# A change to a kernel

A Trainium2 kernel in Tile. Each change is traced through the code before it is run; then its result is given, and at the end why.

## The inputs

From the reference program:

~~~python
kernel_name = 'mk_adaln_d2_jaxref_r8_4d150e'
~~~

The reference program's inputs, by name, type and shape:

~~~text
L0_attn_x: float32 [4, 1024, 128]
L0_attn_qkv_w: float32 [384, 128]
L0_attn_out_w: float32 [128, 128]
L0_attn_out_b: float32 [128]
L0_ffn_router_w: float32 [8, 128]
L0_ffn_expert_w1: float32 [8, 512, 128]
L0_ffn_expert_b1: float32 [8, 512]
L0_ffn_expert_w2: float32 [8, 128, 512]
L0_ffn_expert_b2: float32 [8, 128]
L0_c: float32 [4, 128]
L0_wmod: float32 [128, 768]
L1_attn_in_proj_w: float32 [384, 128]
L1_attn_in_proj_b: float32 [384]
L1_attn_out_proj_w: float32 [128, 128]
L1_attn_out_proj_b: float32 [128]
L1_attn_Qp_w: float32 [64, 128]
L1_attn_Qp_b: float32 [64]
L1_attn_Kp_w: float32 [64, 128]
L1_attn_Kp_b: float32 [64]
L1_attn_Vp_w: float32 [128, 128]
L1_attn_Vp_b: float32 [128]
L1_attn_lam: float32 []
L1_attn_ff1_w: float32 [512, 128]
L1_attn_ff1_b: float32 [512]
L1_attn_ff2_w: float32 [128, 512]
L1_attn_ff2_b: float32 [128]
L1_attn_ln1_g: float32 [128]
L1_attn_ln1_b: float32 [128]
L1_attn_ln2_g: float32 [128]
L1_attn_ln2_b: float32 [128]
L1_ffn_Wr: float32 [128, 8]
L1_ffn_W1: float32 [8, 128, 512]
L1_ffn_b1: float32 [8, 512]
L1_ffn_W2: float32 [8, 512, 128]
L1_ffn_b2: float32 [8, 128]
L1_c: float32 [4, 128]
L1_wmod: float32 [128, 768]
~~~

## The kernel

This version passes the check below. Parts that the changes do not touch are left out, as marked.

~~~python
import math
from contextlib import ExitStack
import concourse.bass as bass
import concourse.tile as tile
from concourse import mybir
from concourse.masks import make_causal_mask, make_identity, make_upper_triangular
from concourse._compat import with_exitstack
F32 = mybir.dt.float32
AF = mybir.ActivationFunctionType
ALU = mybir.AluOpType
AX = mybir.AxisListType
PSUM = bass.MemoryType.PSUM
P = 128
B, T, C = 4, 1024, 128
NT = T // P
NH = T // 512
E, FF, NK = 8, 512, 4
H, DH, R = 16, 8, 64
G = 4
KK = int(T * 0.2)
# ... lines 21 to 27 left out
SEEK, AIM, DEV = 5, KK - 8, 0.8532
MID = float(T - (AIM + KK))
WIDE, STAY = 0.5, 0.85
ROWS = ["out_b", "vp_b", "ff2_b", "ln1_g", "ln1_b", "ln2_g", "ln2_b"]
@with_exitstack
def kernel_body(ctx: ExitStack, tc: tile.TileContext, a: dict, out: bass.AP):
    nc = tc.nc
    const = ctx.enter_context(tc.tile_pool(name="const", bufs=1))
    small = ctx.enter_context(tc.tile_pool(name="small", bufs=2))
# ... lines 37 to 95 left out
    place = const.tile([P, 4, 8], F32, name="place")
# ... lines 97 to 99 left out
    for l in range(2):
        base.append(const.tile([P, E], F32, name=f"base{l}"))
# ... lines 102 to 107 left out
    flags = const.tile([P, 2, B, NT], F32, name="flags")
# ... lines 109 to 122 left out
    with tc.tile_pool(name="mod", bufs=2) as mp, tc.tile_pool(
# ... lines 124 to 177 left out
    def normalized(dst, src, name):
        n = src.shape[1]
        st = small.tile([P, n, 6], F32, tag="ln_st", name=f"st_{name}")
        mv = small.tile([P, n, 2], F32, tag="ln_mv", name=f"mv_{name}")
# ... lines 182 to 187 left out
        rs = small.tile([P, n], F32, tag="ln_rs", name=f"rs_{name}")
# ... lines 189 to 196 left out
    def transposed(dst, src, ps, name, scale=None, shift=None):
        for h in range(NH):
            pt = ps.tile([P, 4, P], F32, tag="ms", name=f"pt_{name}{h}")
# ... lines 200 to 207 left out
    def route(l, b, hT, wgt, wgtT, pool, ps, places=None):
        pl = ps.tile([P, NT, E], F32, tag="ms", name=f"pl{l}{b}")
# ... lines 210 to 213 left out
        def new(tag, shape):
            return pool.tile(shape, F32, tag=tag, name=f"{tag}_{l}{b}")
# ... lines 216 to 224 left out
        ex = new("r_ex", [P, NT, E])
# ... lines 226 to 228 left out
        top = new("r_top", [P, NT, 8])
# ... lines 230 to 255 left out
            pp = ps.tile([P, NT, E], F32, tag="ms", name=f"pp{b}")
# ... lines 257 to 263 left out
        if places is not None:
# ... lines 265 to 273 left out
            at = new("r_at", [P, NT, 2])
# ... lines 275 to 277 left out
            nc.vector.tensor_tensor(lg, lg, wide(at[:, :, 0]), ALU.is_equal)
            nc.vector.tensor_tensor(lg, lg, wgt, ALU.mult)
            nc.vector.tensor_reduce(both[:, :, 0], lg, AX.X, ALU.add)
            nc.vector.tensor_reduce(both[:, :, 1], wgt, AX.X, ALU.add)
            nc.vector.tensor_tensor(both[:, :, 1], both[:, :, 1], both[:, :, 0], ALU.subtract)
            nc.vector.tensor_scalar(into, at, 1.0, None, ALU.subtract)
            nc.vector.tensor_scalar(
                outof, at, float(E * PLACES[l]), 1.0, ALU.min, ALU.subtract
            )
            if l == 0:
                nc.vector.tensor_reduce(flags[:, 1, b, :], full, AX.X, ALU.max)
            return
        for h in range(NH):
            pw = ps.tile([P, 4, P], F32, tag="ms", name=f"pw{l}{b}{h}")
# ... lines 292 to 296 left out
    def experts(l, w1, w2, act, run=""):
        with tc.tile_pool(name=f"ffn{l}{run}", bufs=2) as fp, tc.tile_pool(
            name=f"ffn_ps{l}{run}", bufs=2, space=PSUM
        ) as ps, tc.tile_pool(name=f"ffn_ps1{l}{run}", bufs=1, space=PSUM) as ps1:
            hTs, wgts, wgtTs = [], [], []
            for b in range(B):
                xn = fp.tile([P, NT, C], F32, tag="xn", name=f"xn{l}{b}")
                normalized(xn, x[:, b], f"f{l}{b}")
                hT = fp.tile([P, T], F32, tag="hT", bufs=B, name=f"hT{l}{b}")
                transposed(
                    hT, xn, ps, f"f{l}{b}",
                    scale=cols[l][:, 4, b : b + 1], shift=cols[l][:, 3, b : b + 1],
                )
                wgt = fp.tile([P, NT, E], F32, tag="wgt", bufs=B, name=f"wgt{l}{b}")
                wgtT = fp.tile([E, T], F32, tag="wgtT", bufs=B, name=f"wgtT{l}{b}")
                route(l, b, hT, wgt, wgtT, fp, ps)
                hTs.append(hT)
                wgts.append(wgt)
                wgtTs.append(wgtT)
            def up(b, h, e):
                hid = fp.tile([P, NK, 512], F32, tag="hid", bufs=3, name=f"hid{l}{b}{h}{e}")
                for k in range(NK):
# ... lines 319 to 323 left out
                    nc.scalar.activation(
                        hid[:, k, :], ph, act, bias=b1[l][:, e * NK + k : e * NK + k + 1]
                    )
                return hid
            def down(b, h, e, hid, acc):
                py = ps.tile([P, 4, C], F32, tag="py", name=f"py{l}{b}{h}{e}")
# ... lines 330 to 335 left out
                for i in range(4):
                    nc.vector.scalar_tensor_tensor(
                        acc[:, i, :], py[:, i, :], wgts[b][:, 4 * h + i, e : e + 1],
                        acc[:, i, :], ALU.mult, ALU.add,
# ... lines 340 to 361 left out
            for b in range(B):
                for h in range(NH):
# ... lines 364 to 373 left out
    def empty(l):
        for b in range(B):
            n = E * PLACES[l] * C // (P * 256)
            nc.sync.dma_start(
                out=sent[l][b].rearrange("(p n r) c -> p n (r c)", p=P, n=n),
                in_=zero.unsqueeze(1).to_broadcast([P, n, 256]),
            )
    def dispatched(l, b, fp, ps):
# ... lines 382 to 385 left out
        transposed(
            hT, xn, ps, f"f{l}{b}",
            scale=cols[l][:, 4, b : b + 1], shift=cols[l][:, 3, b : b + 1],
# ... lines 389 to 391 left out
        into = fp.tile([P, NT, 2], mybir.dt.int32, tag="into", name=f"into{l}{b}")
        outof = fp.tile([P, NT, 2], mybir.dt.int32, tag="outof", bufs=3, name=f"outof{l}{b}")
# ... lines 394 to 408 left out
    def worked(l, b, w1, w2, b2r, act, fp, ps):
# ... lines 410 to 412 left out
        def up(e):
# ... lines 414 to 418 left out
            pt = ps.tile([P, m, p], F32, tag="ms", name=f"ptg{l}{b}{e}")
# ... lines 420 to 422 left out
            nc.vector.tensor_scalar(
                hs, pt.rearrange("c m p -> c (m p)"), cols[l][:, 4, b : b + 1],
                cols[l][:, 3, b : b + 1], ALU.mult, ALU.add,
            )
            hid = fp.tile([P, NK, n], F32, tag="hid", name=f"hid{l}{b}{e}")
            for k in range(NK):
# ... lines 429 to 432 left out
                nc.scalar.activation(
                    hid[:, k, :], ph, act, bias=b1[l][:, e * NK + k : e * NK + k + 1]
                )
            hid_of[e] = hid
        def down(e):
            hid = hid_of.pop(e)
            py = ps.tile([P, m, C], F32, tag="ms", name=f"py{l}{b}{e}")
# ... lines 440 to 446 left out
            nc.vector.tensor_tensor(y[:p], py[:p], rows_of(b2r[:, e, :], m)[:p], ALU.add)
# ... lines 448 to 458 left out
    def gathered(l, b, fp):
        outof, both = told[l, b]
        for h in range(NH):
            acc = fp.tile([P, 4, C], F32, tag="acc", name=f"acc{l}{b}{h}")
            for i in range(4):
                ys = [fp.tile([P, C], F32, tag="ys", bufs=8, name=f"ys{l}{b}{h}{i}{k}") for k in range(2)]
                for k, y in enumerate(ys):
# ... lines 466 to 476 left out
                nc.vector.scalar_tensor_tensor(
                    acc[:, i, :], ys[1], both[:, 4 * h + i, 1:2], acc[:, i, :],
                    ALU.mult, ALU.add,
# ... lines 480 to 491 left out
    def run(*parts):
        for part in parts:
            for _ in part:
                pass
    def placed(l, act):
        with tc.tile_pool(name=f"w{l}", bufs=1) as wpool, tc.tile_pool(
            name=f"f{l}", bufs=2
        ) as fp, tc.tile_pool(name=f"f{l}_ps", bufs=4, space=PSUM) as ps:
            w1, w2 = expert_weights(l, wpool)
            b2r = wpool.tile([P, E, C], F32, name=f"b2r{l}")
            nc.scalar.dma_start(
                out=b2r,
                in_=a[f"b2_{l}"].rearrange("(o e) c -> o e c", o=1).to_broadcast([P, E, C]),
            )
            run(dispatched(l, 0, fp, ps))
            for b in range(B):
                if b + 1 < B:
# ... lines 509 to 512 left out
            run(gathered(l, B - 1, fp))
    empty(0)
    empty(1)
    with tc.tile_pool(name="a0", bufs=2) as ap, tc.tile_pool(
        name="a0_big", bufs=2, space=PSUM
    ) as psb, tc.tile_pool(name="a0_ps", bufs=2, space=PSUM) as ps:
        scale = 1.0 / math.sqrt(C)
        for b in range(B):
# ... lines 521 to 523 left out
            transposed(
                hT, xn, ps, f"a0{b}", scale=cols[0][:, 1, b : b + 1], shift=cols[0][:, 0, b : b + 1]
# ... lines 526 to 528 left out
            for s, dst in ((0, qT), (1, kT)):
                for h in range(NH):
                    cs = slice(h * 512, (h + 1) * 512)
                    pq = ps.tile([P, 512], F32, tag="ms", name="pq")
# ... lines 533 to 535 left out
                    nc.vector.tensor_copy(dst[:, cs], pq)
            v = ap.tile([P, NT, C], F32, name="v")
            for h in range(NH):
                pv = ps.tile([P, 4, C], F32, tag="ms", name="pv")
# ... lines 540 to 546 left out
            def scores(qt):
# ... lines 548 to 556 left out
                nm = small.tile([P, 1], F32, name="nm0")
                nc.vector.tensor_reduce(nm, pscr[:, :n], AX.X, ALU.max, negate=True)
                nms = small.tile([P, 1], F32, name="nms0")
                nc.vector.tensor_scalar_mul(nms, nm, scale)
                pr = ap.tile([P, T], F32, name="pr")
                z = small.tile([P, 1], F32, name="z0")
                nc.scalar.activation(
                    pr[:, :n], pscr[:, :n], AF.Exp, bias=nms, scale=scale, accum_out=z
                )
                rz = small.tile([P, 1], F32, name="rz0")
                nc.vector.reciprocal(rz, z)
                return qt, pr, rz
            def attend(qt, pr, rz):
# ... lines 570 to 579 left out
                pa = ps.tile([P, P], F32, tag="ms", name="pa")
# ... lines 581 to 586 left out
                po = ps.tile([P, C], F32, tag="ms", name="po")
                nc.tensor.matmul(po, lhsT=aT, rhs=out_w, start=True, stop=True)
                o = ap.tile([P, C], F32, name="o0")
                nc.vector.scalar_tensor_tensor(o, po, rz, row["out_b"], ALU.mult, ALU.add)
# ... lines 591 to 599 left out
    before = tc.dram_tile([B, P, NT * C], F32, name="before")
    for b in range(B):
        nc.sync.dma_start(out=before[b], in_=x[:, b].rearrange("p i c -> p (i c)"))
    placed(0, AF.Gelu)
    def attention(general):
        with tc.tile_pool(name=f"a1{general}", bufs=1) as ap, tc.tile_pool(
            name=f"a1w{general}", bufs=2
        ) as wp, tc.tile_pool(name=f"a1_big{general}", bufs=2, space=PSUM) as psb, tc.tile_pool(
            name=f"a1_st{general}", bufs=2, space=PSUM
        ) as pst, tc.tile_pool(name=f"a1_ps{general}", bufs=1, space=PSUM) as ps:
            rscale = 1.0 / math.sqrt(R)
            v_first = [ap.tile([P, H, 32], F32, name=f"v_first{i}") for i in range(2)]
            v_more = [ap.tile([P, NT - 1, H, DH + 1], F32, name=f"v_more{i}") for i in range(2)]
            sVs = [ap.tile([P, NT, C + 1], F32, name=f"sV{i}") for i in range(2)]
            nmw = [ap.tile([P, 4, 4, 32], F32, name=f"nmw{i}") for i in range(2)]
            for i in range(2):
                nc.gpsimd.memset(nmw[i], 0.0)
                nc.gpsimd.memset(v_first[i], 0.0)
                nc.gpsimd.memset(v_first[i][:, :, DH : DH + 1], 1.0)
                nc.gpsimd.memset(v_more[i][:, :, :, DH : DH + 1], 1.0)
# ... lines 620 to 624 left out
            st = {}
            def normal(dst, src, name):
                mv = small.tile([P, NT, 2], F32, tag=f"mv_{name[:2]}", name=f"mv_{name}")
                bn = small.tile([P, NT, 6], F32, tag=f"st_{name[:2]}", name=f"st_{name}")
                for i in range(NT):
                    nc.vector.bn_stats(bn[:, i, :], src[:, i, :])
                for i in range(NT):
                    nc.vector.bn_aggr(mv[:, i, :], bn[:, i, :])
                rs = small.tile([P, NT], F32, tag=f"rs_{name[:2]}", name=f"rs_{name}")
# ... lines 634 to 645 stand in the diff
                    for k in range(4):
                        nc.tensor.transpose(pt[:, k, :], src[:, 4 * h + k, :], ident)
                    nc.scalar.copy(dst[:, half(h)], pt.rearrange("p k t -> p (k t)"))
                    yield
            def project(b, g):
                hT = st[b]["hT"]
                qg = wp.tile([P, T], F32, tag="qg", name="qg")
                kg = wp.tile([P, T], F32, tag="kg", name="kg")
                for s, dst in ((0, qg), (1, kg)):
                    for h in range(NH):
                        pq = ps.tile([P, 512], F32, tag="ms", name="pqg")
# ... lines 657 to 659 left out
                        nc.scalar.activation(
                            dst[:, half(h)], pq, AF.Identity, bias=in_b[:, s, g : g + 1],
                            scale=1.0 if s else hscale,
                        )
                        yield
                st[b]["qk", g] = qg, kg
            def begin(b):
                o = st[b] = {}
                if b >= 2:
                    hurry(ends[b - 2])
                h_ = o["h_"] = ap.tile([P, NT, C], F32, tag="h_", bufs=2, name="h_")
                yield from normal(h_, x[:, b], f"a1{b}")
# ... lines 672 to 675 left out
                if b:
                    hurry(projects[b - 1, G - 1])
                hT = o["hT"] = ap.tile([P, T], F32, tag="hT1", name="hT1")
                yield from turned(hT, h_)
                for h in range(NH):
                    pv = ps.tile([P, 4, C], F32, tag="ms", name="pvh")
# ... lines 682 to 686 left out
                    pv = pv.rearrange("p k (n d) -> p k n d", d=DH)
                    vb = v_b[:, :, :DH].unsqueeze(1)
                    if h == 0:
                        nc.vector.tensor_tensor(
                            v_first[b % 2][:, :, :DH], pv[:, 0], v_b[:, :, :DH], ALU.add
                        )
                        nc.vector.tensor_tensor(
                            v_more[b % 2][:, :3, :, :DH], pv[:, 1:],
                            vb.to_broadcast([P, 3, H, DH]), ALU.add,
                        )
                    else:
                        nc.vector.tensor_tensor(
                            v_more[b % 2][:, 3:, :, :DH], pv,
                            vb.to_broadcast([P, 4, H, DH]), ALU.add,
# ... lines 701 to 707 stand in the diff
                    for h in range(NH):
                        pq = ps.tile([P, 512], F32, tag="ms", name="pq1")
                        nc.tensor.matmul(pq[:R], lhsT=w, rhs=hT[:, half(h)], start=True, stop=True)
                        nc.scalar.activation(dst[:, half(h)], pq[:R], AF.Identity, bias=bias)
                        yield
                for h in range(NH):
                    pv = ps.tile([P, 4, C], F32, tag="ms", name="pv1")
                    for k in range(4):
                        t0 = (4 * h + k) * P
                        nc.tensor.matmul(
                            pv[:, k, :], lhsT=hT[:, t0 : t0 + P], rhs=vp_w, start=True, stop=True
                        )
                    nc.vector.tensor_tensor(
                        sVs[b % 2][:, fours(h), :C], pv, rows_of(row["vp_b"], 4), ALU.add
# ... lines 722 to 727 stand in the diff
                hT, sQ = o["hT"], o["sQ"]
                pn = ps.tile([P, NT, R], F32, tag="ms", name="pkn")
                for i in range(NT):
                    nc.tensor.matmul(
# ... lines 732 to 738 stand in the diff
                nc.scalar.copy(kn[:, :, :R], pn)
                yield
                pg = ps.tile([R, R + 1], F32, tag="ms", name="pg")
                for i in range(NT):
                    nc.tensor.matmul(
                        pg, lhsT=kn[:, i, :R], rhs=kn[:, i, :], start=(i == 0),
                        stop=(i == NT - 1),
                    )
                gram = small.tile([R, R + 1], F32, name="gram", bufs=1)
                nc.vector.tensor_scalar_mul(gram, pg, 1.0 / T)
                kb = small.tile([R, 2], F32, name="kb", bufs=1)
# ... lines 750 to 756 stand in the diff
                        pu[:R], lhsT=gram[:, :R], rhs=sQ[:, half(h)], start=True, stop=True
                    )
                    nc.vector.tensor_tensor(prod[:, half(h)], pu[:R], sQ[:, half(h)], ALU.mult)
                    yield
                pe = ps.tile([P, NT, 3], F32, tag="ms", name="pe")
                for i in range(NT):
                    cs = slice(i * P, (i + 1) * P)
                    nc.tensor.matmul(
                        pe[:, i, 0:1], lhsT=prod[:, cs], rhs=ones[:R, 0:1], start=True, stop=True
# ... lines 766 to 769 left out
                mo = small.tile([P, NT, 3], F32, name="mo", bufs=1)
                nc.vector.tensor_copy(mo, pe)
                sd = small.tile([P, NT], F32, name="sd", bufs=1)
                nc.vector.tensor_tensor(sd, mo[:, :, 1], mo[:, :, 1], ALU.mult)
                nc.vector.tensor_tensor(sd, mo[:, :, 0], sd, ALU.subtract)
# ... lines 775 to 777 left out
                guess = o["guess"] = small.tile([P, NT, 3], F32, name="guess", bufs=2)
                nc.vector.scalar_tensor_tensor(
                    guess[:, :, 0], sd, DEV, mo[:, :, 2], ALU.mult, ALU.add
                )
                for k, w in ((1, -WIDE), (2, WIDE)):
                    nc.vector.tensor_scalar(
                        guess[:, :, k], sd, w * rscale, 1.0, ALU.mult, ALU.add
                    )
                yield
            def looked_at(b, qt, ex, z):
                o = st[b]
                pk = psb.tile([P, T], F32, tag="big", name="pk")
                for h in range(NH):
                    nc.tensor.matmul(
                        pk[:, half(h)], lhsT=o["sQ"][:, qt * P : (qt + 1) * P],
                        rhs=o["sK"][:, half(h)], start=True, stop=True,
                    )
                nm = small.tile([P, 1], F32, name="nm1")
                nc.vector.tensor_reduce(nm, pk, AX.X, ALU.max, negate=True)
                nms = small.tile([P, 1], F32, name="nms1")
                nc.vector.tensor_scalar_mul(nms, nm, rscale)
# ... lines 799 to 808 stand in the diff
                    for k in range(4):
                        cs = slice((4 * h + k) * P, (4 * h + k + 1) * P)
                        nc.tensor.transpose(pt[:, k, :], ex[:, cs], ident)
                    nc.scalar.copy(exT[:, fours(h), :], pt)
                    yield
                po = ps.tile([P, C + 1], F32, tag="ms", name="po1")
                for k in range(NT):
                    nc.tensor.matmul(
                        po, lhsT=exT[:, k, :], rhs=sVs[b % 2][:, k, :],
                        start=(k == 0), stop=(k == NT - 1),
                    )
                ro = small.tile([P, 1], F32, name="ro1")
                nc.vector.scalar_tensor_tensor(ro, z, 1e-9, po[:, C:], ALU.mult, ALU.add)
                nc.vector.reciprocal(ro, ro)
                nc.vector.tensor_mul(ro, ro, osig)
# ... lines 824 to 830 stand in the diff
                    looked_at(b, qt, ex, z)
                    if qt == NT - 1:
                        st[b]["seen"] = True
                    lf = rest_tile("lf")
                    nc.gpsimd.memset(lf[:, T:], -1.0)
                    yield
                    for done_ in range(0, KK, 8):
                        src = lf[:, :T] if done_ else ex
                        top = small.tile([P, 8], F32, name="top")
                        nc.vector.max(top, src)
                        n = min(8, KK - done_)
                        if n == 8:
                            nc.vector.match_replace(lf[:, :T], top, src, 0.0)
                        else:
                            nc.vector.memset(top[:, n:], -1.0)
                            nc.vector.match_replace(lf, top, lf, 0.0)
# ... lines 847 to 863 stand in the diff
                    nc.scalar.activation(
                        now[:, i, 0:1], guess[:, qt, 0:1], AF.Exp, bias=nms, scale=rscale
                    )
                    yield
                if four == NT // 4 - 1:
                    st[b]["seen"] = True
                fs = slice(4 * four, 4 * four + 4)
                for t, k, n in ((low, 1, MID - WIDE * 574.0), (high, 2, MID + WIDE * 574.0)):
                    nc.vector.tensor_tensor(
                        t[:, :, 0], now[:, :, 0], guess[:, fs, k], ALU.mult
                    )
# ... lines 875 to 954 stand in the diff
            def hurry(part):
                for _ in part:
                    pass
            def need(b, g):
                if ("qk", g) not in st[b]:
                    hurry(projects[b, g])
                return st[b]["qk", g]
            def shifted(b, g, h, mx):
                nw = nmw[(2 * g + h) % 2]
                nc.vector.tensor_reduce(nw[:, :, :, DH], mx, AX.X, ALU.max, negate=True)
                yield
                pt = ps.tile([P, 4, P], F32, tag="ms", name="ptm")
# ... lines 967 to 970 left out
                qa = wp.tile([P, 512], F32, name="qa")
                nc.vector.tensor_tensor(
                    qa, pt.rearrange("p q t -> p (q t)"), need(b, g)[0][:, half(h)], ALU.add
# ... lines 974 to 976 left out
            def maxima(b, g, h):
                if g == 0:
                    hurry(begins[b])
                qg, kg = need(b, g)
                mx = small.tile([P, 4, 4, 2], F32, name="mxh")
                for q in range(4):
                    t0 = (4 * h + q) * P
                    for kh in range(2):
                        for j0 in (2, 0):
# ... lines 986 to 992 left out
                            nc.vector.tensor_reduce(
                                mx[:, q, j0 : j0 + 2, kh], pm, AX.X, ALU.max
                            )
                            if (q, kh, j0) == (3, 1, 0):
                                shifts[b, g, h] = shifted(b, g, h, mx)
                                urgent.append(shifts[b, g, h])
                            yield
            def weighed(b, g, h, k, j):
                js = slice(32 * j, 32 * j + 32)
                pw = pst.tile([P, 512], F32, tag="st", name="pw")
                nc.tensor.matmul(
                    pw, lhsT=st[b]["qk", g][1][js, k * P : (k + 1) * P],
# ... lines 1005 to 1007 left out
            def values(b, g, h, k):
# ... lines 1009 to 1012 left out
                for j in range(4):
                    if k:
                        v = v_more[b % 2][:, k - 1, 4 * g + j, :]
                        to = pav[32 * j : 32 * j + DH + 1, :]
                    else:
                        v = v_first[b % 2][:, 4 * g + j, :]
                        to = pav[32 * j : 32 * j + 32, :]
                    nc.tensor.matmul(
                        to, lhsT=v, rhs=pr[:, j, :], start=(k == 0), stop=(k == NT - 1)
                    )
                if k == NT - 1:
                    raw = wp.tile([P, 512], F32, name="raw")
                    nc.scalar.copy(raw, pavs.pop((b, g, h)))
# ... lines 1026 to 1032 stand in the diff
                pr = pr.rearrange("p q (j d) -> p q j d", d=32)
                rden = small.tile([P, 4, 4, 1], F32, name="rden")
                nc.vector.reciprocal(rden, pr[:, :, :, DH : DH + 1])
                nc.vector.tensor_tensor(
                    st[b]["cn"][:, fours(h), g], pr[:, :, :, :DH],
                    rden.to_broadcast([P, 4, 4, DH]), ALU.mult,
                )
                yield
            def end(b):
                o = st[b]
                h_, sp = o["h_"], o["sp"]
                cn = o["cn"].rearrange("p i g j d -> p i (g j d)")
                nc.gpsimd.tensor_add(h_, h_, rows_of(o_b))
                nc.gpsimd.tensor_add(sp, sp, h_)
                ctxT = ap.tile([P, T], F32, tag="x1T", name="ctxT")
                yield from turned(ctxT, cn)
                for h in range(NH):
                    pdn = ps.tile([P, 4, C], F32, tag="ms", name="pdn")
# ... lines 1051 to 1056 left out
                    ss = sp[:, fours(h), :]
                    nc.vector.scalar_tensor_tensor(ss, pdn, sig, ss, ALU.mult, ALU.add)
                    yield
                x1 = h_
                yield from normal(x1, sp, f"l1{b}")
# ... lines 1062 to 1065 left out
                x1T = ap.tile([P, T], F32, tag="x1T", name="x1T")
                yield from turned(x1T, x1)
                nc.gpsimd.tensor_add(x1, x1, rows_of(row["ff2_b"]))
                for q in range(4):
                    hid = wp.tile([P, NK, 256], F32, name="hid1", bufs=1)
                    for k0 in range(0, NK, 2):
                        ph = ps.tile([P, 2, 256], F32, tag="ms", name="ph1")
                        for k in range(2):
                            nc.tensor.matmul(
                                ph[:, k, :], lhsT=ff1_w[:, (k0 + k) * P : (k0 + k + 1) * P],
                                rhs=x1T[:, q * 256 : (q + 1) * 256], start=True, stop=True,
                            )
                        for k in range(2):
                            nc.scalar.activation(
                                hid[:, k0 + k, :], ph[:, k, :], AF.Relu,
                                bias=ff1_b[:, k0 + k : k0 + k + 1],
                            )
                        yield
                    pf = ps.tile([P, 2, C], F32, tag="ms", name="pf")
# ... lines 1085 to 1090 left out
                    xs = x1[:, 2 * q : 2 * q + 2, :]
                    nc.vector.tensor_tensor(xs, pf, xs, ALU.add)
                    yield
                yield from normal(sp, x1, f"l2{b}")
                for t in (row["ln2_g"], row["ln2_b"], brow[1][:, b, 0, :]):
                    op = nc.gpsimd.tensor_add if t is row["ln2_b"] else nc.gpsimd.tensor_mul
                    op(sp, sp, rows_of(t))
# ... lines 1098 to 1119 stand in the diff
                    hurry(shifts[b, g, h])
                prs[b, g, h, k] = wp.tile([P, 4, 512], F32, name="prT")
                weighed(b, g, h, k, 0)
                weighed(b, g, h, k, 1)
                next(ahead, None)
# ... lines 1125 to 1131 stand in the diff
                    if next(urgent[0], 0) == 0:
                        urgent.pop(0)
                        if urgent and next(urgent[0], 0) == 0:
                            urgent.pop(0)
                elif g + 1 < G and 2 <= at % 16 <= 6:
                    next(projects[b, g + 1], None)
                weighed(b, g, h, k, 2)
                weighed(b, g, h, k, 3)
                next(ahead, None)
                if b:
                    next(ends[b - 1], None)
                if at >= 36 and b + 1 < B:
                    next(begins[b + 1], None)
                    if at < 48 and at % 2:
# ... lines 1146 to 1161 stand in the diff
    attention(0)
    placed(1, AF.Relu)
    again = const.tile([1, 1], mybir.dt.int32, name="again")
    with tc.tile_pool(name="fl", bufs=1) as fp, tc.tile_pool(
        name="fl_ps", bufs=1, space=PSUM
    ) as ps:
        worst = fp.tile([P, 1], F32, name="worst")
        nc.vector.tensor_reduce(worst, flags, AX.XYZ, ALU.max)
# ... lines 1170 to 1172 left out
        nc.vector.tensor_scalar(again, pf, 0.5, None, ALU.is_gt)
    with tc.If(nc.values_load(again, min_val=0, max_val=1) > 0):
        for b in range(B):
            nc.sync.dma_start(out=x[:, b].rearrange("p i c -> p (i c)"), in_=before[b])
        with tc.tile_pool(name="w0g", bufs=1) as wpool:
# ... lines 1178 to 1180 left out
        with tc.tile_pool(name="w1g", bufs=1) as wpool:
            w1, w2 = expert_weights(1, wpool)
            experts(1, w1, w2, AF.Relu, "g")
def _laid_out(i):
    import numpy as np
    f = {k: np.asarray(v) for k, v in i.items()}
    def heads(w):
        w = w.reshape(G, 4, DH, *w.shape[1:])
        p = np.zeros((G, 4, 32, *w.shape[3:]), w.dtype)
        p[:, :, :DH] = w
        return p.reshape(G, P, *w.shape[3:])
    in_w, in_b = f["L1_attn_in_proj_w"], f["L1_attn_in_proj_b"]
    bq, bk, bv = (heads(in_b[s * C : (s + 1) * C]) for s in range(3))
    bv.reshape(G, 4, 32)[:, :, DH] = 1.0
    o_w = heads(f["L1_attn_out_proj_w"].T)
    o_w[0, DH] = f["L1_attn_out_proj_b"]
    g = {
        "x": f["L0_attn_x"].reshape(B * T, C),
# ... lines 1199 to 1213 left out
        "v_b": bv.reshape(1, G * P),
        "o_w": o_w.transpose(1, 0, 2),
        "qp_w": f["L1_attn_Qp_w"].T,
        "qp_b": f["L1_attn_Qp_b"].reshape(R, 1),
        "kp_w": f["L1_attn_Kp_w"].T,
        "kp_b": f["L1_attn_Kp_b"].reshape(R, 1),
# ... lines 1220 to 1233 left out
def kernel(**inputs):
    import concourse.bacc as _bacc
    import concourse.tile as _tile
    from concourse import mybir as _mybir
    from concourse.bass_utils import run_bass_kernel_spmd as _run
    nc = _bacc.Bacc("TRN2", target_bir_lowering=False, num_devices=1)
    arrays, args = {}, {}
    for name, v in _laid_out(inputs).items():
        arrays[f"in_{name}_dram"] = v
        args[name] = nc.dram_tensor(
            f"in_{name}_dram", v.shape, _mybir.dt.from_np(v.dtype), kind="ExternalInput"
        ).ap()
    out = nc.dram_tensor("out_0_dram", (B * T, C), F32, kind="ExternalOutput").ap()
# ... lines 1247 to 1249 left out
    return r.results[0]["out_0_dram"].reshape(B, T, C)
~~~

## The check

Each version is built for the chip and then run in the instruction-level simulator with its race detector on. The run must end, and the outputs must be finite and agree with the reference within bounds. A version can fail by a data race, a semaphore race, a deadlock, NaN or inf, wrong values, a read of memory that it has not written, or a refusal by the build. The simulator fills memory that was never written with NaN and refuses most reads of bytes that still belong to an earlier tile. Tile gives a tile its slot at its first write; tiles of one tag take their slots in the order in which the code first writes them, while other ready work may be reordered; a deadlock over slots is found when the kernel is built.

## Change 1, to the kernel above

~~~diff
--- before.py
+++ after.py
@@ -634,12 +634,15 @@
                 nc.vector.tensor_scalar_add(rs, mv[:, :, 1], EPS)
                 nc.gpsimd.tensor_tensor(rs, rs, mhalf, ALU.pow)
                 yield
+                nb = small.tile([P, NT], F32, tag=f"nb_{name[:2]}", name=f"nb_{name}")
+                nc.vector.scalar_tensor_tensor(nb, mv[:, :, 0], -1.0, rs, ALU.mult, ALU.mult)
                 for i in range(NT):
-                    nc.vector.tensor_scalar(
-                        dst[:, i, :], src[:, i, :], mv[:, i, 0:1], rs[:, i : i + 1],
-                        ALU.subtract, ALU.mult,
-                    )
-                yield
+                    nc.scalar.activation(
+                        dst[:, i, :], src[:, i, :], AF.Identity, bias=nb[:, i : i + 1],
+                        scale=rs[:, i : i + 1],
+                    )
+                    if i % 4 == 3:
+                        yield
             def turned(dst, src):
                 for h in range(NH):
                     pt = ps.tile([P, 4, P], F32, tag="ms", name="pt1")
@@ -701,7 +704,7 @@
                         )
                     yield
                 while b and "seen" not in st[b - 1]:
-                    next(tops[b - 1])
+                    next(tops[b - 1, len(parts) - 1])
                 sQ = o["sQ"] = ap.tile([R, T], F32, tag="sQ", name="sQ")
                 sK = o["sK"] = ap.tile([R, T], F32, tag="sK", name="sK")
                 for w, bias, dst in ((qp_w, qp_b, sQ), (kp_w, kp_b, sK)):
@@ -722,6 +725,8 @@
                     )
                     yield
                 if not general:
+                    if b >= 2:
+                        hurry(ends[b - 2])
                     yield from guessed(b)
             def guessed(b):
                 o = st[b]
@@ -732,7 +737,7 @@
                         pn[:, i, :], lhsT=hT[:, i * P : (i + 1) * P], rhs=kp_w,
                         start=True, stop=True,
                     )
-                kn = wp.tile([P, T], F32, tag="gs", bufs=1, name="kn")[
+                kn = ap.tile([P, T], F32, tag="x1T", name="kn")[
                     :, : NT * (R + 1)
                 ].rearrange("p (i r) -> p i r", r=R + 1)
                 nc.gpsimd.memset(kn[:, :, R:], 1.0)
@@ -750,7 +755,7 @@
                 nc.vector.tensor_copy(kb[:, 0:1], gram[:, R:])
                 nc.vector.tensor_tensor(kb[:, 1:2], gram[:, R:], kp_b, ALU.add)
                 yield
-                prod = wp.tile([P, T], F32, tag="gs", bufs=1, name="prod")[:R]
+                prod = ap.tile([P, T], F32, tag="x1T", name="prod")[:R]
                 for h in range(NH):
                     pu = ps.tile([P, 512], F32, tag="ms", name="pu")
                     nc.tensor.matmul(
@@ -799,10 +804,14 @@
                 nc.scalar.activation(ex, pk, AF.Exp, bias=nms, scale=rscale, accum_out=z)
                 return nms
             def row_tile(name, **kw):
-                return wp.tile([P, T], F32, tag="exq", bufs=4, name=name)
+                return wp.tile([P, T], F32, tag="exq", bufs=8, name=name)
             def rest_tile(name):
-                return wp.tile([P, T + 8], F32, tag="lfq", bufs=4, name=name)
+                return wp.tile([P, T + 8], F32, tag="lfq", name=name)
             def ended(b, qt, ex, z):
+                if "sp" not in st[b]:
+                    if b:
+                        hurry(ends[b - 1])
+                    st[b]["sp"] = ap.tile([P, NT, C], F32, tag="sp", name="sp")
                 exT = wp.tile([P, NT, P], F32, name="exT", bufs=1)
                 for h in range(NH):
                     pt = ps.tile([P, 4, P], F32, tag="ms", name="ptk")
@@ -824,7 +833,6 @@
                 nc.vector.tensor_scalar_mul(st[b]["sp"][:, qt, :], po[:, :C], ro)
                 yield
             def every(b):
-                st[b]["sp"] = ap.tile([P, NT, C], F32, tag="sp", bufs=2, name="sp")
                 for qt in range(NT):
                     ex = row_tile("ex")
                     z = small.tile([P, 1], F32, name="z1")
@@ -847,17 +855,15 @@
                         yield
                     nc.vector.tensor_tensor(ex, ex, lf[:, :T], ALU.subtract)
                     yield from ended(b, qt, ex, z)
-            def quick(b):
-                st[b]["sp"] = ap.tile([P, NT, C], F32, tag="sp", bufs=2, name="sp")
-                for four in range(NT // 4):
-                    yield from looked(b, four)
             def looked(b, four):
+                def new(name, shape, dt=F32):
+                    return small.tile(shape, dt, tag=f"{name}{four}", name=name)
                 guess = st[b]["guess"]
                 exs = [row_tile("exq") for _ in range(4)]
-                z = small.tile([P, 4], F32, name="zq")
-                now = small.tile([P, 4, 3], F32, name="now")
-                ends = small.tile([P, 2, 4, 3], F32, name="ends")
-                low, high = ends[:, 0], ends[:, 1]
+                z = new("zq", [P, 4])
+                now = new("now", [P, 4, 3])
+                ends_ = new("ends", [P, 2, 4, 3])
+                low, high = ends_[:, 0], ends_[:, 1]
                 for i, ex in enumerate(exs):
                     qt = 4 * four + i
                     nms = looked_at(b, qt, ex, z[:, i : i + 1])
@@ -875,80 +881,84 @@
                     nc.vector.memset(t[:, :, 1:3], n)
                 for step in range(SEEK):
                     for i, ex in enumerate(exs):
-                        junk = rest_tile("junk")[:, :T]
+                        junk = wp.tile([P, T], mybir.dt.bfloat16, name="junk", bufs=1)
                         nc.scalar.activation(
                             junk, ex, AF.Sign, bias=now[:, i, 0:1], scale=-1.0,
                             accum_out=now[:, i, 1:2],
                         )
-                        if i % 2:
-                            yield
+                        yield
                     nc.vector.tensor_copy(now[:, :, 2], now[:, :, 1])
                     if step:
                         nc.vector.tensor_scalar(
-                            ends[:, :, :, 2], ends[:, :, :, 2], STAY, MID * (1.0 - STAY),
+                            ends_[:, :, :, 2], ends_[:, :, :, 2], STAY, MID * (1.0 - STAY),
                             ALU.mult, ALU.add,
                         )
                     count = now[:, :, 1:2].to_broadcast([P, 4, 3])
                     for t, op in ((low, ALU.is_le), (high, ALU.is_gt)):
-                        side_ = small.tile([P, 4, 3], mybir.dt.int32, name="side_")
+                        side_ = new("side_", [P, 4, 3], mybir.dt.int32)
                         nc.vector.tensor_scalar(side_, count, MID, None, op)
                         nc.vector.copy_predicated(t, side_, now)
                     if step < SEEK - 1:
-                        gap = small.tile([P, 4, 3], F32, name="gap")
+                        gap = new("gap", [P, 4, 3])
                         nc.vector.tensor_tensor(gap, low, high, ALU.subtract)
-                        rg = small.tile([P, 4], F32, name="rg")
+                        rg = new("rg", [P, 4])
                         nc.vector.reciprocal(rg, gap[:, :, 2])
                         nc.vector.scalar_tensor_tensor(
                             rg, low[:, :, 2], MID, rg, ALU.subtract, ALU.mult
                         )
                         nc.vector.tensor_tensor(rg, rg, gap[:, :, 0], ALU.mult)
-                        now = small.tile([P, 4, 3], F32, name="now")
+                        now = new("now", [P, 4, 3])
                         nc.vector.tensor_tensor(now[:, :, 0], low[:, :, 0], rg, ALU.subtract)
                     yield
-                side_ = small.tile([P, 4, 3], mybir.dt.int32, name="side_")
+                side_ = new("side_", [P, 4, 3], mybir.dt.int32)
                 nc.vector.tensor_scalar(
                     side_, low[:, :, 1:2].to_broadcast([P, 4, 3]), float(T - 2 * KK) - 0.5,
                     None, ALU.is_gt,
                 )
                 nc.vector.copy_predicated(high, side_, low)
-                best = small.tile([P, 4, 8], F32, name="best")
-                lfs = []
-                for i, ex in enumerate(exs):
-                    lf = rest_tile("lfq")
-                    nc.gpsimd.memset(lf[:, T:], -1.0)
+                for two in range(0, 4, 2):
+                    end_ = high[:, two : two + 2]
+                    best = new("best", [P, 2, 8])
+                    lfs = []
+                    for i in range(2):
+                        lf = rest_tile("lfq")
+                        nc.gpsimd.memset(lf[:, T:], -1.0)
+                        ex = exs[two + i]
+                        nc.vector.scalar_tensor_tensor(
+                            lf[:, :T], ex, end_[:, i, 0:1], ex, ALU.is_le, ALU.mult
+                        )
+                        nc.vector.max(best[:, i, :], lf[:, :T])
+                        lfs.append(lf)
+                        yield
+                    pick = new("pick", [P, 2, 8])
+                    nc.vector.tensor_tensor(
+                        pick, best, end_[:, :, 0:1].to_broadcast([P, 2, 8]), ALU.is_equal
+                    )
+                    same = new("same", [P, 2])
+                    nc.vector.tensor_reduce(same, pick, AX.X, ALU.add)
+                    more = new("more", [P, 2, 1])
+                    nc.vector.tensor_tensor(more[:, :, 0], end_[:, :, 1], same, ALU.add)
+                    nc.vector.tensor_scalar(more, more, 0.5, KK - 0.5 * T, ALU.mult, ALU.add)
+                    bad = new("bad", [P, 2])
+                    nc.vector.tensor_scalar(bad, more[:, :, 0], 4.0, None, ALU.subtract)
+                    nc.vector.tensor_tensor(bad, bad, bad, ALU.mult)
+                    nc.vector.tensor_scalar(bad, bad, 16.5, None, ALU.is_gt)
                     nc.vector.scalar_tensor_tensor(
-                        lf[:, :T], ex, high[:, i, 0:1], ex, ALU.is_le, ALU.mult
-                    )
-                    nc.vector.max(best[:, i, :], lf[:, :T])
-                    lfs.append(lf)
-                    yield
-                pick = small.tile([P, 4, 8], F32, name="pick")
-                nc.vector.tensor_tensor(
-                    pick, best, high[:, :, 0:1].to_broadcast([P, 4, 8]), ALU.is_equal
-                )
-                same = small.tile([P, 4], F32, name="same")
-                nc.vector.tensor_reduce(same, pick, AX.X, ALU.add)
-                more = small.tile([P, 4, 1], F32, name="more")
-                nc.vector.tensor_tensor(more[:, :, 0], high[:, :, 1], same, ALU.add)
-                nc.vector.tensor_scalar(more, more, 0.5, KK - 0.5 * T, ALU.mult, ALU.add)
-                bad = small.tile([P, 4], F32, name="bad")
-                nc.vector.tensor_scalar(bad, more[:, :, 0], 4.0, None, ALU.subtract)
-                nc.vector.tensor_tensor(bad, bad, bad, ALU.mult)
-                nc.vector.tensor_scalar(bad, bad, 16.5, None, ALU.is_gt)
-                nc.vector.scalar_tensor_tensor(
-                    flags[:, 0, b, fs], same, 7.5, bad, ALU.is_gt, ALU.max
-                )
-                taken = small.tile([P, 4, 8], mybir.dt.int32, name="taken")
-                nc.vector.tensor_tensor(
-                    taken, place, more.to_broadcast([P, 4, 8]), ALU.is_lt
-                )
-                top = small.tile([P, 4, 8], F32, name="topq")
-                nc.vector.memset(top, -1.0)
-                nc.vector.copy_predicated(top, taken, best)
-                for i, (ex, lf) in enumerate(zip(exs, lfs)):
-                    nc.vector.match_replace(lf, top[:, i, :], lf, 0.0)
-                    nc.gpsimd.tensor_tensor(ex, ex, lf[:, :T], ALU.subtract)
-                    yield
+                        flags[:, 0, b, 4 * four + two : 4 * four + two + 2], same, 7.5, bad,
+                        ALU.is_gt, ALU.max,
+                    )
+                    taken = new("taken", [P, 2, 8], mybir.dt.int32)
+                    nc.vector.tensor_tensor(
+                        taken, place[:, :2], more.to_broadcast([P, 2, 8]), ALU.is_lt
+                    )
+                    top = new("topq", [P, 2, 8])
+                    nc.vector.memset(top, -1.0)
+                    nc.vector.copy_predicated(top, taken, best)
+                    for i in range(2):
+                        ex, lf = exs[two + i], lfs[i]
+                        nc.vector.match_replace(lf, top[:, i, :], lf, 0.0)
+                        nc.gpsimd.tensor_tensor(ex, ex, lf[:, :T], ALU.subtract)
+                        yield
                 for i, ex in enumerate(exs):
                     yield from ended(b, 4 * four + i, ex, z[:, i : i + 1])
             urgent = []
@@ -1026,7 +1036,7 @@
                     urgent.append(divided(b, g, h, raw))
             def divided(b, g, h, raw):
                 if (g, h) == (0, 0):
-                    st[b]["cn"] = ap.tile([P, NT, G, 4, DH], F32, tag="cn", bufs=2, name="cn")
+                    st[b]["cn"] = ap.tile([P, NT, G, 4, DH], F32, tag="cn", name="cn")
                 pr = ps.tile([P, 4, P], F32, tag="ms", name="pr")
                 for q in range(4):
                     nc.tensor.transpose(pr[:, q, :], raw[:, q * P : (q + 1) * P], ident)
@@ -1098,22 +1108,28 @@
                     yield
                 nc.gpsimd.tensor_add(x[:, b], x[:, b], sp)
                 yield
+            units = [(b, g, h) for b in range(B) for g in range(G) for h in range(NH)]
+            steps = [(*u, k) for u in units for k in range(NT)]
+            per = len(steps) // B
             begins = {b: begin(b) for b in range(B)}
             ends = {b: end(b) for b in range(B)}
             projects = {(b, g): project(b, g) for b in range(B) for g in range(G)}
-            tops = {b: every(b) if general else quick(b) for b in range(B)}
+            if general:
+                parts = [(every, NT * 32, 0, per)]
+            else:
+                parts = [(looked, 49, 0, 42), (looked, 49, 22, per)]
+            tops = {}
+            for b in range(B):
+                for f, (part, _, _, _) in enumerate(parts):
+                    tops[b, f] = part(b) if general else part(b, f)
             qas, prs, pavs, shifts = {}, {}, {}, {}
-            units = [(b, g, h) for b in range(B) for g in range(G) for h in range(NH)]
-            steps = [(*u, k) for u in units for k in range(NT)]
-            per = len(steps) // B
             ahead = (x for u in units for x in maxima(*u))
             hurry(begins[0])
             for n in range(20):
                 next(ahead)
                 while urgent:
                     hurry(urgent.pop(0))
-            top_pace = (NT * 32 if general else 78) / (per - 1)
-            owed = 0.0
+            owed = [0.0] * len(parts)
             for n, (b, g, h, k) in enumerate(steps):
                 at = n % per
                 if (b, g, h) not in qas:
@@ -1125,7 +1141,8 @@
                 if n:
                     values(*steps[n - 1])
                 if at == 0 and n:
-                    hurry(tops[b - 1])
+                    for f in range(len(parts)):
+                        hurry(tops[b - 1, f])
                     while urgent:
                         hurry(urgent.pop(0))
                 if urgent:
@@ -1146,16 +1163,17 @@
                         next(begins[b + 1], None)
                 if 49 <= at <= 53 and b + 1 < B:
                     next(projects[b + 1, 0], None)
-                owed += top_pace
-                while owed >= 1.0:
-                    owed -= 1.0
-                    next(tops[b], None)
-                if at == per - 1:
-                    owed = 0.0
-                    if b:
-                        hurry(ends[b - 1])
+                for f, (_, pauses, first, last) in enumerate(parts):
+                    if at == 0:
+                        owed[f] = 0.0
+                    if at >= first:
+                        owed[f] += pauses / (last - first - 1)
+                    while owed[f] >= 1.0:
+                        owed[f] -= 1.0
+                        next(tops[b, f], None)
             values(*steps[-1])
-            hurry(tops[B - 1])
+            for f in range(len(parts)):
+                hurry(tops[B - 1, f])
             while urgent:
                 hurry(urgent.pop(0))
             hurry(ends[B - 1])
~~~

### Trace

1. Hunks in order.
 - `normal`: a new [P, 8] tile `nb` (tags `nb_a1`, `nb_l1`, `nb_l2`). The VectorE scaling becomes ScalarE Identity with per-partition bias and scale, and two pauses replace one.
 - `begin`: the wait for "seen" indexes `tops[b - 1, len(parts) - 1]`, and a `hurry(ends[b - 2])` stands before `guessed`.
 - `guessed`: `kn` and `prod` move from tag `gs` to `x1T` in `ap` (bufs=1).
 - `row_tile` goes 4 to 8 slots, `rest_tile` 4 to 2. `ended` makes `sp` itself, now one slot, after `hurry(ends[b - 1])`.
 - `quick` goes. `looked` gets small tags per `four`, a bf16 `junk`, and its tail in pairs.
 - `cn` goes 2 slots to 1.
 - The driver has `parts`, `tops[b, f]`, `owed[f]`; the `hurry(ends[b - 1])` at `at == per - 1` goes.

2. `normal`. `nb = (mean * -1) * rs`, then `rs*x + nb`, which equals `(x - mean)*rs`. The Trainium skill's ScalarE page gives `func(scale * in + bias)` with [128,1] pointers for both operands, so the form is legal and all operands are SBUF fp32. `mv` comes from `bn_aggr` and `rs` from the GpSimd `pow`, both before the yield; `nb` is written whole before the loop. `dst` and `src` differ in all three uses (`h_`/x, `x1`/`sp`, `sp`/`x1`). Rounding changes at fp32 level only.

3. Does the extra pause let `projects[b + 1, 0]` (at 49 to 53) meet a missing `hT`? `normal` now pauses 3 times and `turned` 2; lines 672-675 are left out. `begins[b + 1]` is advanced once per step from 36 and again on odd steps below 48: 13 + 6 = 19 calls by step 48. Both halves of `hT` are written by about the sixth. Room is ample.

4. `x1T`, one slot. First-write order: kn(0), prod(0) in `hurry(begins[0])`; kn(1), prod(1) in block 0; then ctxT(0), x1T(0) from `ends[0]` in block 1; then kn(2), prod(2). Could kn(2) come in the middle of `ends[0]`, while ctxT(0) or x1T(0) still has readers to be written? `begin(2)` calls `hurry(ends[0])` at its head and again before `guessed`, so all readers precede. Could ctxT(1) come in the middle of `guessed(2)`? `maxima(2, 0, 0)` does `hurry(begins[b])`; `ahead` stands at 20 + 2n, reaching 128 per block near step 54 of the block before, while `ends[1]` starts at step 0 of block 2. Inside `guessed`, kn is last read by the `pg` matmuls, before prod. Width: 8 * 65 = 520 of 1024 columns, with column 64 set by the memset. The order is clean.

5. `sp`, one slot. sp(b) is first written in `ended`, which runs `hurry(ends[b - 1])` first, so every reader of sp(b-1), down to the final add into `x[:, b]`, is already written. Does `end(b)` read all eight rows? At `at == 0` both `tops[b - 1, f]` are hurried before `next(ends[b - 1], None)`; part 0 fills rows 0-3 and part 1 rows 4-7. `ended` runs for every b, which replaces the removed hurry, and `ends[B - 1]` is hurried last. `end` never advances `tops`, so no generator enters itself. The name `ends` in `ended` is the closure's dictionary; the local tile is now `ends_`, so it does not shadow.

6. `cn`, one slot. cn(b) is first written by `divided(b, 0, 0)`, queued when `values` runs k = 7, at step 8 of the block. cn(b-1) is read in `turned(ctxT, cn)`, the first two calls of `ends[b - 1]`, at steps 0 and 1. Its own last `divided` is hurried at step 0 by `while urgent`. No overlap in code order.

7. Pauses of `looked`: 4, then 5 * (4 + 1) = 25, then 2 * (2 + 2) = 8, then 4 * 3 = 12; total 49, which matches the constant. Part 0 moves 49/41 = 1.195 per step and ends by step 41. Part 1 moves the same from 22 and ends about step 63, with the hurry at the next `at == 0` for any remainder.

8. `lfq`, two slots and two parts: could A0, B0, A1 be the order of first writes? Then A0 would wait on `best` of A1, which would wait for a slot, and B0, in the other slot, would wait on `best` of B1, first written after A1: a cycle. Part 0's lfq span is pauses 29 to 37, steps 24 to 31. Part 1's begins at 22 + 29/1.195, about step 46. `begin(b + 1)` can push part 1 only until "seen", reached after four pauses, about step 26, before `begin` starts at 36. So the loop there does not move it. The spans never meet. Within a part, pair 2 is first written after pair 1's GpSimd subtract, its last reader. Closed by the counts.

9. `exq`, eight slots: part 0 of b holds 4, part 1 holds 4; part 0 of b+1 takes the slots that part 0 of b left by step 41. `exT` (bufs=1): part 0's `ended` covers steps 31 to 41, part 1's from about 53, so it is never split between two users.

10. "seen" guards `sQ`/`sK`. It is set by part 1 (`four == NT // 4 - 1`); part 0's `looked_at` calls ended in the first steps of the block. `begin(b + 1)` overwrites from step 36 on. `sVs[(b+1) % 2]` was last read in block b-1, and `guess` has two slots. Both parts' readers precede.

11. The tail in pairs: `end_` is [P,2,3], `best`, `pick`, `taken`, `topq` [P,2,8], `more` [P,2,1], flags slice of 2 at `4*four + two`: 0, 2, 4, 6. All eight flags are written. `place[:, :2]` is equal to rows 2-3 only if place repeats along dim 1; its fill is left out (97-99). Its use against a count, `is_lt`, was the same for every query, so nothing printed tells the rows apart. Small tags rotate within one part in code order, and the per-`four` tags keep the two parts from sharing slots.

12. `junk` in bf16: signs are exact there, and the count goes to fp32 `now`. The skill's activation-table page says the accumulator adds the fp32 results, so the count is unchanged. Nothing reads `junk`; its single slot is rewritten by ScalarE only. A builder objection would concern the accumulating output, which is fp32.

13. Space per partition inside attention: +16384 (exq), -8256 (lfq, two of 4128), -4096 (sp), -4096 (cn), -4096 (gs), +2048 (junk) = -2112. Small tags, padded to 32 B, go from about 1920 to 2816, plus 192 for `nb`: +1088. Net about -1 KB there. `small` outlives the phase, so other phases gain about 1 KB; their totals cannot be formed.

14. General mode: one part, `every`, `part(b)`, index 0 in `begin`; `sp` comes from `ended` the same way, and `lf` uses one lfq at a time. Consistent.

15. No fault was found. The riskiest new access is the two-slot `lfq` shared by two interleaved `looked` parts; the start at 22 with 49 pauses in 42 steps keeps their spans apart. Behind it stands the single `sp` slot, closed by `hurry(ends[b - 1])` in `ended`. The forecast is a pass, with small residual risk in space elsewhere and in the unseen fill of `place`.

Verdict before the run: it passes the check (chance of passing: 86 in 100).

### Result

The version passed the check. It also gave the right result on a Trainium2 chip.

## Why change 1 passed

A near version deadlocked:

~~~text
DeadlockException: Deadlock detected!
Tile h__25091 (needed by I-25175, InstActivation from kernel.py::640) is waiting for a slot of tag 'h_' (without tag= or offset=, a tile's tag is its name) of pool 'a11' (bufs=2); all of that tag's slots are held by h__20246, h__22042.
Tile pt1_23687 (needed by I-23688, InstMatmult from kernel.py::650) is waiting for a slot of tag 'ms' of pool 'a1_ps1' (bufs=1); all of that tag's slots are held by po1_23676.
Tile sp_23819 (needed by I-23824, InstTensorScalarPtr from kernel.py::833) is waiting for a slot of tag 'sp' (without tag= or offset=, a tile's tag is its name) of pool 'a11' (bufs=1); all of that tag's slots are held by sp_20770.
[cut]
~~~

From that version to this one:

~~~diff
--- before.py
+++ after.py
@@ -809,4 +809,8 @@
                 return wp.tile([P, T + 8], F32, tag="lfq", name=name)
             def ended(b, qt, ex, z):
+                if "sp" not in st[b]:
+                    if b:
+                        hurry(ends[b - 1])
+                    st[b]["sp"] = ap.tile([P, NT, C], F32, tag="sp", name="sp")
                 exT = wp.tile([P, NT, P], F32, name="exT", bufs=1)
                 for h in range(NH):
@@ -823,8 +827,4 @@
                         start=(k == 0), stop=(k == NT - 1),
                     )
-                if "sp" not in st[b]:
-                    if b:
-                        hurry(ends[b - 1])
-                    st[b]["sp"] = ap.tile([P, NT, C], F32, tag="sp", name="sp")
                 ro = small.tile([P, 1], F32, name="ro1")
                 nc.vector.scalar_tensor_tensor(ro, z, 1e-9, po[:, C:], ALU.mult, ALU.add)
~~~

The easiest place to break was the single `sp` slot, because writing `sp` for batch b first needs all of `end(b - 1)`. `ended` calls `hurry(ends[b - 1])` at its head, before it holds any tile of tag `ms`. That tag has one PSUM slot in `ps`.

The near version made the same call after the `po1` matmuls and before `ro`, which reads `po[:, C:]`. Its message shows the cycle: `pt1_23687` waits for the `ms` slot held by `po1_23676`, and `sp_23819` waits for `sp_20770`. The hurried `end` likely needs `pt1` in `turned`. The readers of `po1` stand after it in code, and one of them, `nc.vector.tensor_scalar_mul(st[b]["sp"][:, qt, :], po[:, :C], ro)`, needs the new `sp`. The old `sp` is released only by that `end`. The `h_` wait is likely downstream.

The rule comes from the check's statement, that tiles of one tag are first written in code order, and from the message.

The pools `a11` and `a1_ps1` are those of `attention(1)`. There `every` is paced at 256/63 pauses per step, so `ended` likely comes before the one-per-step `ends[b - 1]` has finished. With the call at the head, `end` takes and frees `ms` tiles before `po1` exists.

The trace in hindsight. Step 5 decided the forecast: `hurry(ends[b - 1])` precedes the first write of `sp`. It stopped at the order of readers of `sp` and did not ask which `ms` slot is held when the hurry runs. Step 14 passed over `attention(1)` as "Consistent", and step 15 named `lfq` as the riskiest access, while the near run broke on `sp` and `ms`. So the pass was reached on partial reasons. The recounts hold: 49 pauses, 49/41, 19 calls, -2112 and +1088 bytes. Step 11 rested on the left-out fill of `place`; step 13 left other phases' space open. The pass settles that the build found room and the outputs agreed; the chip result was right too.

To carry over. When a generator drains another one, as `ended` drains `ends[b - 1]` to free a single-slot tile, check at that call which tiles are written and still have readers to come, and whether the drained code needs a slot of the same tag.
